# A change to a kernel

A Trainium2 kernel in Tile for eight cores. Each change is traced through the code before it is run; then its result is given, and at the end why.

## The inputs

From the reference program:

~~~python
kernel_name = 'mk_adj_preln_d2_adj_r2_700eb2'
~~~

The reference program's inputs, by name, type and shape, before any split over the cores:

~~~text
x: bfloat16 [6144, 128]
adj: bfloat16 [6144, 6144]
L0_gnn_u: bfloat16 [6144, 2]
L0_gnn_W1: bfloat16 [128, 128]
L0_gnn_b1: bfloat16 [128]
L0_gnn_W2: bfloat16 [128, 128]
L0_gnn_b2: bfloat16 [128]
L0_gnn_Wg: bfloat16 [256, 128]
L0_gnn_bg: bfloat16 [128]
L0_gnn_Wn: bfloat16 [128, 2]
L0_gnn_bn: bfloat16 [2]
L0_gnn_g_in: bfloat16 [128]
L0_gnn_b_in: bfloat16 [128]
L0_gnn_g_out: bfloat16 [128]
L0_gnn_b_out: bfloat16 [128]
L1_gnn_W: bfloat16 [128, 128]
L1_gnn_b: bfloat16 [128]
L1_gnn_a_s: bfloat16 [128, 1]
L1_gnn_a_r: bfloat16 [128, 1]
~~~

## The kernel

This version passes the check below. Lines that stand in the diff are not repeated here, as marked.

~~~python
from concourse import mybir
import concourse.bass as bass
A = mybir.AluOpType
F = mybir.ActivationFunctionType
BF = mybir.dt.bfloat16
F32 = mybir.dt.float32
R8 = ("core_a", "core_b", "hbm")
# ... lines 8 to 13 stand in the diff
    return ap.rearrange("(o d) -> o d", o=1)
def col(ap):
    return ap.rearrange("(d o) -> d o", o=1)
def kernel(tc, ins, outs):
    nc = tc.nc
# ... lines 19 to 313 stand in the diff
~~~

## The check

Each version is built for the chip and then run in the instruction-level simulator with its race detector on. The run must end, and the outputs must be finite and agree with the reference within bounds. A version can fail by a data race, a semaphore race, a deadlock, NaN or inf, wrong values, a read of memory that it has not written, or a refusal by the build. The simulator fills memory that was never written with NaN and refuses most reads of bytes that still belong to an earlier tile. Tile gives a tile its slot at its first write; tiles of one tag take their slots in the order in which the code first writes them, while other ready work may be reordered; a deadlock over slots is found when the kernel is built. The race detector takes semaphore waits and drains, with what follows from them, as order. Queue order serves between TensorE's matmuls and transposes, except in the row-tile case below; on another engine it does not order a compute instruction's write after an earlier compute instruction's read, whatever the distance. It also counts as data races, when nothing orders them, two engines on one PSUM bank and 32-partition quadrant, reads included; two matmuls from different row tiles of one tiling mode into one bank and quadrant; and two Pool instructions in which different Q7 cores both read or both write the same 16 partitions, the cores being counted from each operand's start partition. A wait on an engine's compute instruction covers its earlier compute instructions. Most reads of SBUF or PSUM bytes last written under another tensor's name are refused, padding included.

## Change 1, to the kernel above

~~~diff
--- before.py
+++ after.py
@@ -8,6 +8,7 @@
 NT = 6
 NJ = 48
 HW = 132
+NA = 4
 def input_shard_spec():
     return {"adj": (R8, None), "x": (R8, None), "L0_gnn_u": (R8, None)}
 def row(ap):
@@ -19,295 +20,365 @@
     V, S, T, G, SP = nc.vector, nc.scalar, nc.tensor, nc.gpsimd, nc.sync
     adj, out = ins["adj"], outs[0]
     groups = [list(range(8))]
-    natural = (0, 1)
-    with tc.sbuf_pool(name="const", bufs=1) as cp, tc.sbuf_pool(name="big", bufs=1) as big:
-        early = tc.sbuf_pool(name="early", bufs=1)
-        ea = early.__enter__()
-        def ct(shape, dt, name):
-            return ea.tile(shape, dt, name=name)
+    with tc.sbuf_pool(name="const", bufs=1) as cp, tc.sbuf_pool(name="big", bufs=1) as big, \
+            tc.sbuf_pool(name="ep", bufs=1) as ep, tc.sbuf_pool(name="l1", bufs=3) as l1:
         def kt(shape, dt, name):
             return cp.tile(shape, dt, name=name)
         AT = big.tile([128, NT, NJ, 128], BF, name="AT")
         NM = big.tile([128, NT, NJ, 128], BF, name="NM")
-        zall = big.tile([128, 8, NT, 128], BF, name="zall")
-        hall = big.tile([128, 8, NT, HW], BF, name="hall")
-        hmine = ct([128, NT, HW], BF, "hmine")
-        zmine = ct([128, NT, 128], BF, "zmine")
-        xb = ct([128, NT, 128], BF, "xb")
-        ub = ct([128, NT, 2], BF, "ub")
-        SP.dma_start(out=xb[:], in_=ins["x"][:, :].rearrange("(t p) d -> p t d", p=128))
-        S.dma_start(out=ub[:], in_=ins["L0_gnn_u"][:, :].rearrange("(t p) d -> p t d", p=128))
-        gin = ct([128, 128], BF, "gin")
-        bin_ = ct([128, 128], BF, "bin_")
-        gout = ct([128, 128], BF, "gout")
-        bout = ct([128, 128], BF, "bout")
-        S.dma_start(out=gin[:], in_=ins["L0_gnn_g_in"][:].partition_broadcast(128))
-        S.dma_start(out=bin_[:], in_=ins["L0_gnn_b_in"][:].partition_broadcast(128))
-        wn = ct([128, 2], BF, "wn")
-        S.dma_start(out=wn[:], in_=ins["L0_gnn_Wn"][:, :])
-        bnr = ct([128, 2], BF, "bnr")
-        S.dma_start(out=bnr[:], in_=ins["L0_gnn_bn"][:].partition_broadcast(128))
-        if True:
-            nats = []
-            for it in natural:
-                an = NM[:, 4 + it, :, :]
-                SP.dma_start(out=an, in_=adj[it * 128:(it + 1) * 128, :].rearrange("p (j q) -> p j q", q=128))
-                nats.append(an)
-            w1 = ct([128, 128], BF, "w1")
-            w2 = ct([128, 128], BF, "w2")
-            wg1 = ct([128, 128], BF, "wg1")
-            wg2 = ct([128, 128], BF, "wg2")
-            wl = ct([128, 128], BF, "wl")
-            asr = ct([128, 2], BF, "asr")
-            bl1 = ct([128, 1], BF, "bl1")
-            brow = ct([1, 4, 128], BF, "brow")
-            S.dma_start(out=w1[:], in_=ins["L0_gnn_W1"][:, :])
-            S.dma_start(out=w2[:], in_=ins["L0_gnn_W2"][:, :])
-            S.dma_start(out=wg1[:], in_=ins["L0_gnn_Wg"][0:128, :])
-            S.dma_start(out=wg2[:], in_=ins["L0_gnn_Wg"][128:256, :])
-            S.dma_start(out=wl[:], in_=ins["L1_gnn_W"][:, :])
-            S.dma_start(out=asr[:, 0:1], in_=ins["L1_gnn_a_r"][:, :])
-            S.dma_start(out=asr[:, 1:2], in_=ins["L1_gnn_a_s"][:, :])
-            S.dma_start(out=bl1[:], in_=col(ins["L1_gnn_b"][:]))
-            for k, nm in enumerate(("L0_gnn_b1", "L0_gnn_bg", "L0_gnn_b2", "L1_gnn_b")):
-                S.dma_start(out=brow[:, k, :], in_=row(ins[nm][:]))
-            S.dma_start(out=gout[:], in_=ins["L0_gnn_g_out"][:].partition_broadcast(128))
-            S.dma_start(out=bout[:], in_=ins["L0_gnn_b_out"][:].partition_broadcast(128))
-            ident = kt([128, 128], BF, "ident")
-            ones = kt([128, 128], BF, "ones")
-            mhalf = kt([128, NT], F32, "mhalf")
-            G.memset(ident[:], 0.0)
-            G.affine_select(out=ident[:], in_=ident[:], compare_op=A.not_equal, fill=1.0, base=0,
-                            pattern=[[-1, 128]], channel_multiplier=1)
-            G.memset(ones[:], 1.0)
-            G.memset(mhalf[:], -0.5)
-            zrow = kt([1, 512], BF, "zrow")
-            G.memset(zrow[:], 0.0)
-            with tc.psum_pool(name="pro", bufs=1) as pro, tc.psum_pool(name="ptr", bufs=2) as ptr, \
-                    tc.sbuf_pool(name="wk", bufs=1) as wk:
-                def rstd(dst, var_ap, n):
-                    V.tensor_scalar(out=dst, in0=var_ap, scalar1=1e-5, scalar2=None, op0=A.add)
-                    G.tensor_tensor(out=dst, in0=dst, in1=mhalf[:, 0:n], op=A.pow)
-                def stats(src, n, tag, pool):
-                    st = pool.tile([128, NT, 6], F32, name="st" + tag)
-                    mv = pool.tile([128, NT, 2], F32, name="mv" + tag)
-                    rs = pool.tile([128, NT], F32, name="rs" + tag)
-                    for t in range(n):
-                        V.bn_stats(out=st[:, t, :], in_=src[:, t, :])
-                    for t in range(n):
-                        V.bn_aggr(out=mv[:, t, :], in_=st[:, t, :])
-                    rstd(rs[:, 0:n], mv[:, 0:n, 1], n)
-                    return mv, rs
-                dwn = ct([128, 2, 128], BF, "dwn")
-                V.tensor_scalar(out=dwn[:, 0, :], in0=ident[:], scalar1=wn[:, 1:2], scalar2=None, op0=A.mult)
-                V.tensor_scalar(out=dwn[:, 1, :], in0=ident[:], scalar1=wn[:, 0:1], scalar2=-1.0, op0=A.mult, op1=A.mult)
-                pwd = pro.tile([128, 512], F32, name="pm")
-                T.matmul(pwd[:, 0:128], lhsT=ones[:], rhs=dwn[:, 0, :], start=True, stop=False)
-                T.matmul(pwd[:, 0:128], lhsT=ones[:], rhs=dwn[:, 1, :], start=False, stop=True)
-                wd = ct([128, 128], F32, "wd")
-                V.tensor_copy(out=wd[:], in_=pwd[:, 0:128])
-                uc = wk.tile([128, NT, 2], F32, name="uc")
-                V.tensor_scalar(out=uc[:], in0=ub[:], scalar1=1e-10, scalar2=1.0, op0=A.max, op1=A.min)
-                S.activation(out=uc[:], in_=uc[:], func=F.Ln)
-                V.tensor_scalar(out=uc[:], in0=uc[:], scalar1=-1.0, scalar2=1e-10, op0=A.mult, op1=A.add)
-                S.activation(out=uc[:], in_=uc[:], func=F.Ln)
-                gd = wk.tile([128, NT], F32, name="gd")
-                V.tensor_tensor(out=gd[:], in0=uc[:, :, 0], in1=uc[:, :, 1], op=A.subtract)
-                bnd = wk.tile([128, 1], F32, name="bnd")
-                V.tensor_tensor(out=bnd[:], in0=bnr[:, 1:2], in1=bnr[:, 0:1], op=A.subtract)
-                V.tensor_scalar(out=gd[:], in0=gd[:], scalar1=bnd[:], scalar2=None, op0=A.add)
-                mv1, rs1 = stats(xb, NT, "1", wk)
-                nm1 = wk.tile([128, NT], F32, name="nm1")
-                V.scalar_tensor_tensor(out=nm1[:], in0=mv1[:, :, 0], scalar=-1.0, in1=rs1[:], op0=A.mult, op1=A.mult)
-                h = ct([128, NT, 128], F32, "h")
-                for t in range(NT):
-                    S.activation(out=h[:, t, :], in_=xb[:, t, :], func=F.Relu, scale=rs1[:, t:t + 1], bias=nm1[:, t:t + 1])
-                mv2, rs2 = stats(h, NT, "2", wk)
-                xn = NM[:, 3, 0:12, :].bitcast(F32).rearrange("p (t a) b -> p t (a b)", a=2)
-                for t in range(NT):
-                    V.tensor_scalar(out=xn[:, t, :], in0=h[:, t, :], scalar1=mv2[:, t, 0:1], scalar2=rs2[:, t:t + 1],
-                                    op0=A.subtract, op1=A.mult)
-                V.tensor_tensor(out=xn, in0=xn, in1=gin[:, None, :].to_broadcast([128, NT, 128]), op=A.mult)
-                V.tensor_tensor(out=xn, in0=xn, in1=bin_[:, None, :].to_broadcast([128, NT, 128]), op=A.add)
-                lg = NM[:, 3, 12:24, :].bitcast(F32).rearrange("p (t a) b -> p t (a b)", a=2)
-                dl = wk.tile([128, NT], F32, name="dl")
-                V.tensor_tensor(out=lg, in0=xn, in1=wd[:, None, :].to_broadcast([128, NT, 128]), op=A.mult)
-                V.reduce_sum(out=dl[:], in_=lg, axis=mybir.AxisListType.X)
-                gate = ct([128, NT], F32, "gate")
-                V.tensor_tensor(out=dl[:], in0=dl[:], in1=gd[:], op=A.add)
-                V.tensor_scalar(out=gate[:], in0=dl[:], scalar1=0.0, scalar2=None, op0=A.is_gt)
-                for t in range(NT):
-                    V.tensor_scalar(out=zmine[:, t, :], in0=xn[:, t, :], scalar1=gate[:, t:t + 1], scalar2=None, op0=A.mult)
-                with tc.collective(replica_groups=groups, shared_outs=[zall[:]], sems=1) as cc:
-                    inc = cc.remote_dma_broadcast_einops(zall[:], zmine[:], remote_sem=cc.sems[0],
-                                                         repeat="R p t d -> S p R t d")
-                    cc.wait_inc(cc.sems[0], inc, acquire=[zall[:]])
-                xnb = NM[:, 3, 24:30, :]
-                S.copy(out=xnb, in_=xn)
-                xnT = ct([128, NT, 128], BF, "xnT")
-                pt = ptr.tile([128, 8, 128], BF, name="ptr")
-                for t in range(NT):
-                    T.transpose(pt[:, t, :], xnb[:, t, :], ident[:])
-                S.copy(out=xnT[:], in_=pt[:, 0:NT, :])
-                gdg = NM[:, 3, 30:36, :]
-                for t in range(NT):
-                    G.tensor_scalar(out=gdg[:, t, :], in0=ident[:], scalar1=gate[:, t:t + 1], scalar2=None, op0=A.mult)
-                gbc = ct([128, NT, 128], BF, "gbc")
-                for half in range(2):
-                    pg = pro.tile([128, 512], F32, name="pm")
-                    T.matmul(pg[:, 0:384], lhsT=ones[:], rhs=gdg[:, 3 * half:3 * half + 3, :], start=True, stop=True)
-                    S.copy(out=gbc[:, 3 * half:3 * half + 3, :], in_=pg[:, 0:384])
-                xres = ct([128, NT, 128], F32, "xres")
-                G.tensor_tensor(out=xres[:], in0=xb[:], in1=bout[:, None, :].to_broadcast([128, NT, 128]), op=A.add)
-                rhs1 = ct([128, 3, 128], BF, "rhs1")
-                rhs2 = ct([128, 3, 128], BF, "rhs2")
-                G.tensor_scalar(out=rhs1[:, 0, :], in0=w1[:], scalar1=0.5, scalar2=None, op0=A.mult)
-                G.tensor_copy(out=rhs1[:, 1, :], in_=wg1[:])
-                G.tensor_scalar(out=rhs1[:, 2, :], in0=w1[:], scalar1=0.5, scalar2=None, op0=A.mult)
-                G.tensor_scalar(out=rhs2[:, 0, :], in0=w2[:], scalar1=-0.5, scalar2=None, op0=A.mult)
-                G.tensor_copy(out=rhs2[:, 1, :], in_=wg2[:])
-                G.tensor_scalar(out=rhs2[:, 2, :], in0=w2[:], scalar1=0.5, scalar2=None, op0=A.mult)
-                rb1 = ct([1, 3, 128], BF, "rb1")
-                rb2 = ct([1, 3, 128], BF, "rb2")
-                G.tensor_scalar(out=rb1[:, 0, :], in0=brow[:, 0, :], scalar1=0.5, scalar2=None, op0=A.mult)
-                G.tensor_copy(out=rb1[:, 1, :], in_=brow[:, 1, :])
-                G.tensor_scalar(out=rb1[:, 2, :], in0=brow[:, 0, :], scalar1=0.5, scalar2=None, op0=A.mult)
-                G.tensor_scalar(out=rb2[:, 0, :], in0=brow[:, 2, :], scalar1=-0.5, scalar2=None, op0=A.mult)
-                G.memset(rb2[:, 1, :], 0.0)
-                G.tensor_scalar(out=rb2[:, 2, :], in0=brow[:, 2, :], scalar1=0.5, scalar2=None, op0=A.mult)
-                wcat = ct([128, HW], BF, "wcat")
-                wsb = ct([128, 128], BF, "wsb")
-                bcat = ct([1, HW], BF, "bcat")
-                bsb = ct([1, 128], BF, "bsb")
-                G.memset(wcat[:, 128:130], 0.0)
-                G.memset(bcat[:, 128:130], 1.0)
-                ptw = ptr.tile([128, 8, 128], BF, name="ptr")
-                T.transpose(ptw[:, 0, :], wl[:], ident[:])
-                V.tensor_copy(out=wcat[:, 0:128], in_=ptw[:, 0, :])
-                pa = pro.tile([128, 512], F32, name="pm")
-                T.matmul(pa[:, 0:2], lhsT=wl[:], rhs=asr[:], start=True, stop=True)
-                V.tensor_copy(out=wcat[:, 130:132], in_=pa[:, 0:2])
-                V.tensor_copy(out=wsb[:], in_=pa[:, 1:2].to_broadcast([128, 128]))
-                pb = pro.tile([128, 512], F32, name="pm")
-                T.matmul(pb[0:1, 0:2], lhsT=bl1[:], rhs=asr[:], start=True, stop=True)
-                G.tensor_copy(out=bcat[:, 0:128], in_=brow[:, 3, :])
-                V.tensor_copy(out=bcat[:, 130:132], in_=pb[0:1, 0:2])
-                V.tensor_copy(out=bsb[:], in_=pb[0:1, 1:2].to_broadcast([1, 128]))
-                for it, an in zip(natural, nats):
-                    for b in range(6):
-                        pt = ptr.tile([128, 8, 128], BF, name="ptr")
-                        for k in range(8):
-                            T.transpose(pt[:, k, :], an[:, b * 8 + k, :], ident[:])
-                        if b % 2:
-                            S.copy(out=AT[:, it, b * 8:b * 8 + 8, :], in_=pt[:])
-                        else:
-                            V.tensor_copy(out=AT[:, it, b * 8:b * 8 + 8, :], in_=pt[:])
-        for it in range(NT):
-            if it not in natural:
-                SP.dma_start_transpose(out=AT[:, it, :, :], in_=adj[it * 128:(it + 1) * 128, :])
-        for it in range(NT):
-            V.tensor_scalar(out=NM[:, it, :, :], in0=AT[:, it, :, :], scalar1=0.0, scalar2=-1.0, op0=A.is_gt, op1=A.add)
+        zall = big.tile([128, 8 * NT * 128], BF, name="zall")
+        zv = zall[:].rearrange("p (r t d) -> p r t d", r=8, t=NT)
+        hall = [big.tile([128, 8, NA, HW], BF, name="hallA"), big.tile([128, 8, NT - NA, HW], BF, name="hallB")]
+        hmine = kt([128, NT, HW], BF, "hmine")
+        zmine = kt([128, NT, 128], BF, "zmine")
+        scr = NM[:, 2:4, :, :].rearrange("p a j q -> p (a j q)")
+        pos = [0]
+        def sc(dims, dt):
+            n = 1
+            for d in dims:
+                n *= d
+            w = n * (2 if dt == F32 else 1)
+            ap = scr[:, pos[0]:pos[0] + w]
+            pos[0] += w
+            assert pos[0] <= 2 * NJ * 128
+            if dt == F32:
+                ap = ap.bitcast(F32)
+            if len(dims) == 2:
+                ap = ap.rearrange("p (a b) -> p a b", a=dims[0])
+            return ap
+        xb = sc([NT, 128], BF)
+        ub = kt([128, NT, 2], BF, "ub")
+        gin = sc([128], BF)
+        bin_ = sc([128], BF)
+        wnb = sc([128, 2], BF)
+        bnr = kt([128, 2], BF, "bnr")
+        SP.dma_start(out=xb, in_=ins["x"][:, :].rearrange("(t p) d -> p t d", p=128))
+        SP.dma_start(out=ub[:], in_=ins["L0_gnn_u"][:, :].rearrange("(t p) d -> p t d", p=128))
+        SP.dma_start(out=wnb, in_=ins["L0_gnn_Wn"][:, :].partition_broadcast(128))
+        SP.dma_start(out=gin, in_=ins["L0_gnn_g_in"][:].partition_broadcast(128))
+        SP.dma_start(out=bin_, in_=ins["L0_gnn_b_in"][:].partition_broadcast(128))
+        SP.dma_start(out=bnr[:], in_=ins["L0_gnn_bn"][:].partition_broadcast(128))
+        w1 = sc([128], BF)
+        SP.dma_start(out=w1, in_=ins["L0_gnn_W1"][:, :])
+        an = [NM[:, 4, :, :], NM[:, 5, :, :]]
+        SP.dma_start(out=an[0], in_=adj[0:128, :].rearrange("p (j q) -> p j q", q=128))
+        w2 = sc([128], BF)
+        wg = sc([2, 128], BF)
+        wl = sc([128], BF)
+        asr = kt([128, 2], BF, "asr")
+        bl1 = kt([128, 1], BF, "bl1")
+        brow = kt([1, 4, 128], BF, "brow")
+        gout = kt([128, 128], BF, "gout")
+        bout = sc([128], BF)
+        SP.dma_start(out=w2, in_=ins["L0_gnn_W2"][:, :])
+        SP.dma_start(out=wg, in_=ins["L0_gnn_Wg"][:, :].rearrange("(k p) d -> p k d", p=128))
+        SP.dma_start(out=wl, in_=ins["L1_gnn_W"][:, :])
+        SP.dma_start(out=asr[:, 0:1], in_=ins["L1_gnn_a_r"][:, :])
+        SP.dma_start(out=asr[:, 1:2], in_=ins["L1_gnn_a_s"][:, :])
+        SP.dma_start(out=bl1[:], in_=col(ins["L1_gnn_b"][:]))
+        SP.dma_start(out=gout[:], in_=ins["L0_gnn_g_out"][:].partition_broadcast(128))
+        SP.dma_start(out=an[1], in_=adj[128:256, :].rearrange("p (j q) -> p j q", q=128))
+        SP.dma_start(out=bout, in_=ins["L0_gnn_b_out"][:].partition_broadcast(128))
+        for k, nm in enumerate(("L0_gnn_b1", "L0_gnn_bg", "L0_gnn_b2", "L1_gnn_b")):
+            SP.dma_start(out=brow[:, k, :], in_=row(ins[nm][:]))
+        ident = kt([128, 128], BF, "ident")
+        ones = kt([128, 128], BF, "ones")
+        mhalf = kt([128, NT], F32, "mhalf")
+        zrow = kt([1, 400], BF, "zrow")
+        G.memset(mhalf[:], -0.5)
+        G.memset(ident[:], 0.0)
+        G.affine_select(out=ident[:], in_=ident[:], compare_op=A.not_equal, fill=1.0, base=0,
+                        pattern=[[-1, 128]], channel_multiplier=1)
+        G.memset(ones[:], 1.0)
+        G.memset(zrow[:], 0.0)
+        G.memset(hmine[:, :, 131:132], 0.0)
+        pv_ = tc.psum_pool(name="pv", bufs=2)
+        pv = pv_.__enter__()
+        pe_ = tc.psum_pool(name="pe", bufs=2)
+        pe = pe_.__enter__()
+        ph_ = tc.psum_pool(name="ph", bufs=1)
+        ph = ph_.__enter__()
+        def rstd(dst, var_ap, n):
+            V.tensor_scalar(out=dst, in0=var_ap, scalar1=1e-5, scalar2=None, op0=A.add)
+            G.tensor_tensor(out=dst, in0=dst, in1=mhalf[:, 0:n], op=A.pow)
+        def stats(src, n, st, mv, rs):
+            for t in range(n):
+                V.bn_stats(out=st[:, t, :], in_=src[:, t, :])
+            for t in range(n):
+                V.bn_aggr(out=mv[:, t, :], in_=st[:, t, :])
+            rstd(rs, mv[:, 0:n, 1], n)
+        wk = lambda n, shape: kt([128] + shape, F32, n)
+        uc = wk("uc", [NT, 2])
+        gd = wk("gd", [NT])
+        cb = wk("cb", [4])
+        st1, mv1, rs1, nm1 = wk("st1", [NT, 6]), wk("mv1", [NT, 2]), wk("rs1", [NT]), wk("nm1", [NT])
+        st2, mv2, rs2 = wk("st2", [NT, 6]), wk("mv2", [NT, 2]), wk("rs2", [NT])
+        dot, gate = wk("dot", [NT]), wk("gate", [NT])
+        gateb = kt([128, NT], BF, "gateb")
+        h = sc([NT, 128], F32)
+        hb = kt([128, NT, 128], BF, "hb")
+        xn = sc([NT, 128], BF)
+        wd = sc([128], F32)
+        wdg = sc([128], F32)
+        junk = sc([128], F32)
+        V.tensor_scalar(out=uc[:], in0=ub[:], scalar1=1e-10, scalar2=1.0, op0=A.max, op1=A.min)
+        S.activation(out=uc[:], in_=uc[:], func=F.Ln)
+        V.tensor_scalar(out=uc[:], in0=uc[:], scalar1=-1.0, scalar2=1e-10, op0=A.mult, op1=A.add)
+        S.activation(out=uc[:], in_=uc[:], func=F.Ln)
+        hv = [slice(0, 3), slice(3, 6)]
+        for s_ in hv:
+            stats(xb[:, s_, :], 3, st1[:, s_, :], mv1[:, s_, :], rs1[:, s_])
+        V.tensor_tensor(out=wd, in0=wnb[:, :, 1], in1=wnb[:, :, 0], op=A.subtract)
+        V.scalar_tensor_tensor(out=wdg, in0=wd, scalar=1.0, in1=gin, op0=A.mult, op1=A.mult, accum_out=cb[:, 0:1])
+        V.scalar_tensor_tensor(out=junk, in0=wd, scalar=1.0, in1=bin_, op0=A.mult, op1=A.mult, accum_out=cb[:, 1:2])
+        for s_ in hv:
+            V.scalar_tensor_tensor(out=nm1[:, s_], in0=mv1[:, s_, 0], scalar=-1.0, in1=rs1[:, s_], op0=A.mult, op1=A.mult)
+            for t in range(s_.start, s_.stop):
+                S.activation(out=h[:, t, :], in_=xb[:, t, :], func=F.Relu, scale=rs1[:, t:t + 1], bias=nm1[:, t:t + 1])
+        V.tensor_tensor(out=gd[:], in0=uc[:, :, 1], in1=uc[:, :, 0], op=A.subtract)
+        V.tensor_tensor(out=cb[:, 2:3], in0=bnr[:, 0:1], in1=bnr[:, 1:2], op=A.subtract)
+        V.tensor_tensor(out=cb[:, 2:3], in0=cb[:, 2:3], in1=cb[:, 1:2], op=A.subtract)
+        V.tensor_scalar(out=gd[:], in0=gd[:], scalar1=cb[:, 2:3], scalar2=None, op0=A.add)
+        V.tensor_scalar(out=cb[:, 3:4], in0=cb[:, 0:1], scalar1=-1.0, scalar2=None, op0=A.mult)
+        for s_ in hv:
+            stats(h[:, s_, :], 3, st2[:, s_, :], mv2[:, s_, :], rs2[:, s_])
+            for t in range(s_.start, s_.stop):
+                V.scalar_tensor_tensor(out=junk, in0=h[:, t, :], scalar=1.0, in1=wdg, op0=A.mult, op1=A.mult,
+                                       accum_out=dot[:, t:t + 1])
+            V.scalar_tensor_tensor(out=dot[:, s_], in0=mv2[:, s_, 0], scalar=cb[:, 3:4], in1=dot[:, s_],
+                                   op0=A.mult, op1=A.add)
+        for s_ in hv:
+            V.tensor_tensor(out=dot[:, s_], in0=dot[:, s_], in1=rs2[:, s_], op=A.mult)
+            V.tensor_tensor(out=gate[:, s_], in0=dot[:, s_], in1=gd[:, s_], op=A.is_gt)
+            for t in range(s_.start, s_.stop):
+                V.tensor_scalar(out=xn[:, t, :], in0=h[:, t, :], scalar1=mv2[:, t, 0:1], scalar2=rs2[:, t:t + 1],
+                                op0=A.subtract, op1=A.mult)
+            V.tensor_tensor(out=xn[:, s_, :], in0=xn[:, s_, :], in1=gin[:, None, :].to_broadcast([128, 3, 128]), op=A.mult)
+            V.tensor_tensor(out=xn[:, s_, :], in0=xn[:, s_, :], in1=bin_[:, None, :].to_broadcast([128, 3, 128]), op=A.add)
+            for t in range(s_.start, s_.stop):
+                V.tensor_scalar(out=zmine[:, t, :], in0=xn[:, t, :], scalar1=gate[:, t:t + 1], scalar2=None, op0=A.mult)
+        with tc.collective(replica_groups=groups, shared_outs=[zall[:]], sems=1) as cc:
+            inc = cc.remote_dma_broadcast_einops(zv, zmine[:], remote_sem=cc.sems[0],
+                                                 repeat="R p t d -> S p R t d")
+            cc.wait_inc(cc.sems[0], inc, acquire=[zall[:]])
+        for it in range(2, NT):
+            SP.dma_start_transpose(out=AT[:, it, :, :], in_=adj[it * 128:(it + 1) * 128, :])
+        rhs1 = kt([128, 3, 128], BF, "rhs1")
+        rhs2 = kt([128, 3, 128], BF, "rhs2")
+        rb = kt([1, 3, 128], BF, "rb")
+        wcat = kt([128, 130], BF, "wcat")
+        wsb = kt([128, 128], BF, "wsb")
+        bcat = kt([1, 130], BF, "bcat")
+        sb0 = kt([128, 1], F32, "sb0")
+        xnT = kt([128, NT, 128], BF, "xnT")
+        gbc = kt([128, NT, 128], BF, "gbc")
         x1 = kt([128, NT, 128], F32, "x1")
+        G.tensor_scalar(out=rhs1[:, 0, :], in0=w1, scalar1=0.5, scalar2=None, op0=A.mult)
+        G.tensor_scalar(out=rhs2[:, 0, :], in0=w2, scalar1=-0.5, scalar2=None, op0=A.mult)
+        G.tensor_copy(out=rhs1[:, 1, :], in_=wg[:, 0, :])
+        G.tensor_copy(out=rhs2[:, 1, :], in_=wg[:, 1, :])
+        G.tensor_copy(out=rhs1[:, 2, :], in_=rhs1[:, 0, :])
+        G.tensor_scalar(out=rhs2[:, 2, :], in0=rhs2[:, 0, :], scalar1=-1.0, scalar2=None, op0=A.mult)
+        G.tensor_tensor(out=x1[:], in0=xb, in1=bout[:, None, :].to_broadcast([128, NT, 128]), op=A.add)
+        G.tensor_tensor(out=rb[:, 0, :], in0=brow[:, 0, :], in1=brow[:, 2, :], op=A.subtract)
+        G.tensor_scalar(out=rb[:, 0, :], in0=rb[:, 0, :], scalar1=0.5, scalar2=None, op0=A.mult)
+        G.tensor_copy(out=rb[:, 1, :], in_=brow[:, 1, :])
+        G.tensor_tensor(out=rb[:, 2, :], in0=brow[:, 0, :], in1=brow[:, 2, :], op=A.add)
+        G.tensor_scalar(out=rb[:, 2, :], in0=rb[:, 2, :], scalar1=0.5, scalar2=None, op0=A.mult)
+        G.memset(wcat[:, 128:129], 0.0)
+        G.memset(bcat[:, 128:129], 1.0)
+        G.tensor_copy(out=bcat[:, 0:128], in_=brow[:, 3, :])
+        S.copy(out=hb[:], in_=h)
+        G.tensor_copy(out=gateb[:], in_=gate[:])
+        with tc.psum_pool(name="ptr", bufs=2) as ptr:
+            pt = ptr.tile([128, 8, 128], BF, name="ptr")
+            for t in range(NT):
+                T.transpose(pt[:, t, :], xn[:, t, :], ident[:])
+            T.transpose(pt[:, 6, :], wl, ident[:])
+            V.tensor_copy(out=xnT[:], in_=pt[:, 0:NT, :])
+            V.tensor_copy(out=wcat[:, 0:128], in_=pt[:, 6, :])
+            for half in range(2):
+                pg = pe.tile([128, 384], F32, name="pq")
+                for t in range(3):
+                    T.matmul(pg[:, t * 128:(t + 1) * 128], lhsT=gateb[:, 3 * half + t:3 * half + t + 1].to_broadcast([128, 128]),
+                             rhs=ident[:], start=True, stop=True)
+                S.copy(out=gbc[:, 3 * half:3 * half + 3, :], in_=pg[:])
+            pa = pe.tile([128, 384], F32, name="pq")
+            T.matmul(pa[:, 0:2], lhsT=wl, rhs=asr[:], start=True, stop=True)
+            T.matmul(pa[:, 2:3], lhsT=bl1[:].to_broadcast([128, 128]), rhs=asr[:, 1:2], start=True, stop=True)
+            T.matmul(pa[0:1, 4:5], lhsT=bl1[:], rhs=asr[:, 0:1], start=True, stop=True)
+            S.copy(out=wcat[:, 129:130], in_=pa[:, 0:1])
+            S.copy(out=wsb[:], in_=pa[:, 1:2].to_broadcast([128, 128]))
+            S.copy(out=sb0[:], in_=pa[:, 2:3])
+            S.copy(out=bcat[:, 129:130], in_=pa[0:1, 4:5])
+            for it in range(2):
+                for b in range(6):
+                    pt = ptr.tile([128, 8, 128], BF, name="ptr")
+                    for k in range(8):
+                        T.transpose(pt[:, k, :], an[it][:, b * 8 + k, :], ident[:])
+                    if b % 2:
+                        S.copy(out=AT[:, it, b * 8:b * 8 + 8, :], in_=pt[:])
+                    else:
+                        V.tensor_copy(out=AT[:, it, b * 8:b * 8 + 8, :], in_=pt[:])
+        pacc_ = tc.psum_pool(name="pacc", bufs=1)
+        pacc = pacc_.__enter__()
         sbc = kt([128, NT, 128], BF, "sbc")
         s025 = kt([128, NT, 128], BF, "s025")
-        with tc.psum_pool(name="pv", bufs=2) as pv, tc.psum_pool(name="pe", bufs=1) as pe, \
-                tc.psum_pool(name="ph", bufs=1) as ph, tc.sbuf_pool(name="ep", bufs=1) as ep:
-            for g in range(2):
-                i0 = 3 * g
-                sl = slice(i0, i0 + 3)
-                v2 = pv.tile([128, 3, 128], F32, name="v2")
-                for t in range(3):
+        stf, mvf, rsf = wk("stf", [2, 6]), wk("mvf", [2, 2]), wk("rsf", [2])
+        stg, mvg, rsg, nmg = wk("stg", [2, 6]), wk("mvg", [2, 2]), wk("rsg", [2]), wk("nmg", [2])
+        def negmask(it):
+            for q in range(3):
+                js = slice(16 * q, 16 * q + 16)
+                V.tensor_scalar(out=NM[:, it, js, :], in0=AT[:, it, js, :], scalar1=0.0, scalar2=-1.0, op0=A.is_gt, op1=A.add)
+        def layer0(i0, split):
+            sl = slice(i0, i0 + 2)
+            v2 = pv.tile([128, 2, 128], F32, name="v2")
+            if split:
+                for t in range(2):
                     for j in range(NJ):
-                        T.matmul(v2[:, t, :], lhsT=zall[:, j // NT, j % NT, :], rhs=AT[:, i0 + t, j, :],
+                        T.matmul(v2[:, t, :], lhsT=zv[:, j // NT, j % NT, :], rhs=AT[:, i0 + t, j, :],
                                  start=(j == 0), stop=(j == NJ - 1))
-                v2b = ep.tile([128, 3, 128], BF, name="v2b")
-                V.tensor_tensor(out=v2b[:], in0=v2[:], in1=gbc[:, sl, :], op=A.mult)
-                pq = pe.tile([128, 3, 512], F32, name="pq")
-                for t in range(3):
-                    T.matmul(pq[:, t, 0:384], lhsT=ones[0:1, :], rhs=rb1[:], start=True, stop=False)
-                    T.matmul(pq[:, t, 0:384], lhsT=ones[0:1, :], rhs=rb2[:], start=False, stop=False)
-                    T.matmul(pq[:, t, 0:384], lhsT=xnT[:, i0 + t, :], rhs=rhs1[:], start=False, stop=False)
-                    T.matmul(pq[:, t, 0:384], lhsT=v2b[:, t, :], rhs=rhs2[:], start=False, stop=True)
-                th = ep.tile([128, 3, 128], F32, name="th")
-                S.activation(out=th[:], in_=pq[:, :, 128:256], func=F.Tanh, scale=0.5)
-                f = ep.tile([128, 3, 128], F32, name="f")
-                V.tensor_tensor(out=f[:], in0=th[:], in1=pq[:, :, 0:128], op=A.mult)
-                V.tensor_tensor(out=f[:], in0=f[:], in1=pq[:, :, 256:384], op=A.add)
-                V.tensor_tensor(out=f[:], in0=f[:], in1=h[:, sl, :], op=A.add)
-                mv, rs = stats(f, 3, "f", ep)
-                y = ep.tile([128, 3, 128], F32, name="y")
-                for t in range(3):
-                    V.tensor_scalar(out=y[:, t, :], in0=f[:, t, :], scalar1=mv[:, t, 0:1], scalar2=rs[:, t:t + 1],
-                                    op0=A.subtract, op1=A.mult)
-                V.tensor_tensor(out=y[:], in0=y[:], in1=gout[:, None, :].to_broadcast([128, 3, 128]), op=A.mult)
-                V.tensor_tensor(out=x1[:, sl, :], in0=y[:], in1=xres[:, sl, :], op=A.add)
-                mv3, rs3 = stats(x1[:, sl, :], 3, "g", ep)
-                nm3 = ep.tile([128, 3], F32, name="nm3")
-                V.scalar_tensor_tensor(out=nm3[:], in0=mv3[:, 0:3, 0], scalar=-1.0, in1=rs3[:, 0:3], op0=A.mult, op1=A.mult)
-                h1 = ep.tile([128, 3, 128], BF, name="h1")
-                for t in range(3):
-                    S.activation(out=h1[:, t, :], in_=x1[:, i0 + t, :], func=F.Relu, scale=rs3[:, t:t + 1], bias=nm3[:, t:t + 1])
-                pht = ph.tile([128, 3, 128], BF, name="pht")
-                for t in range(3):
-                    T.transpose(pht[:, t, :], h1[:, t, :], ident[:])
-                h1T = ep.tile([128, 3, 128], BF, name="h1T")
-                V.tensor_copy(out=h1T[:], in_=pht[:])
-                phh = ph.tile([128, 3, HW], F32, name="phh")
-                for t in range(3):
-                    T.matmul(phh[:, t, :], lhsT=ones[0:1, :], rhs=bcat[:], start=True, stop=False)
-                    T.matmul(phh[:, t, :], lhsT=h1T[:, t, :], rhs=wcat[:], start=False, stop=True)
-                S.copy(out=hmine[:, sl, 0:130], in_=phh[:, :, 0:130])
-                V.tensor_copy(out=hmine[:, sl, 130:131], in_=phh[:, :, 130:131])
-                V.tensor_tensor(out=hmine[:, sl, 131:132], in0=phh[:, :, 130:131], in1=hmine[:, sl, 130:131], op=A.subtract)
-                phs = pe.tile([128, 3, 128], F32, name="phs")
-                T.matmul(phs[:], lhsT=wsb[:], rhs=h1T[:], start=True, stop=False)
-                for t in range(3):
-                    T.matmul(phs[:, t, :], lhsT=bsb[:], rhs=ones[0:1, :], start=False, stop=(t == 2))
-                S.copy(out=sbc[:, sl, :], in_=phs[:])
-            V.tensor_scalar(out=s025[:], in0=sbc[:], scalar1=0.25, scalar2=None, op0=A.mult)
-        with tc.collective(replica_groups=groups, shared_outs=[hall[:]], sems=1) as cc:
-            inc = cc.remote_dma_broadcast_einops(hall[:], hmine[:], remote_sem=cc.sems[0],
-                                                 repeat="R p t d -> S p R t d")
-            cc.wait_inc(cc.sems[0], inc, acquire=[hall[:]])
-        early.__exit__(None, None, None)
-        rneg = kt([128, 8, NT], F32, "rneg")
-        rpos = kt([128, 8, NT], F32, "rpos")
-        V.tensor_tensor(out=rpos[:], in0=hall[:, :, :, 130], in1=hall[:, :, :, 131], op=A.add)
-        V.tensor_scalar(out=rneg[:], in0=rpos[:], scalar1=-1.0, scalar2=None, op0=A.mult)
-        V.tensor_scalar(out=rpos[:], in0=rpos[:], scalar1=1.25, scalar2=None, op0=A.mult)
-        omine = kt([128, NT, 128], BF, "omine")
-        oall = zall
-        CH = 2
-        with tc.psum_pool(name="pacc", bufs=1) as pacc, tc.sbuf_pool(name="l1", bufs=2) as l1:
-            acc = [pacc.tile([128, 3, 129], F32, name="acc%d" % g) for g in range(2)]
-            for g in range(2):
-                T.matmul(acc[g][:], lhsT=zrow[:, 0:128], rhs=zrow[:, 0:387], start=True, stop=False, skip_group_check=True)
-            for c in range(NJ // CH):
-                m = l1.tile([128, NT, CH, 128], BF, name="m")
-                for k in range(CH):
-                    j = c * CH + k
-                    eng = G
-                    eng.tensor_scalar(out=m[:, :, k, :], in0=sbc[:], scalar1=rneg[:, j // NT, j % NT:j % NT + 1],
-                                      scalar2=rpos[:, j // NT, j % NT:j % NT + 1], op0=A.max, op1=A.add)
-                V.tensor_tensor(out=m[:], in0=m[:], in1=s025[:, :, None, :].to_broadcast([128, NT, CH, 128]), op=A.add)
-                V.tensor_tensor(out=m[:], in0=m[:], in1=AT[:, :, c * CH:(c + 1) * CH, :], op=A.mult)
-                p = l1.tile([128, NT, CH, 128], BF, name="p")
-                S.activation(out=p[:], in_=m[:], func=F.Exp, scale=0.8)
-                for k in range(CH):
-                    j = c * CH + k
-                    rhs = hall[:, j // NT, j % NT, 0:129]
-                    for t in range(NT):
-                        T.matmul(acc[t // 3][:, t % 3, :], lhsT=p[:, t, k, :], rhs=rhs, start=False, stop=False, skip_group_check=True)
-                        T.matmul(acc[t // 3][:, t % 3, :], lhsT=NM[:, t, j, :], rhs=rhs, start=False,
-                                 stop=(j == NJ - 1), skip_group_check=True)
-            for g in range(2):
-                rd = l1.tile([128, 3], F32, name="rd")
-                V.reciprocal(out=rd[:], in_=acc[g][:, :, 128])
-                for t in range(3):
-                    V.scalar_tensor_tensor(out=omine[:, 3 * g + t, :], in0=acc[g][:, t, 0:128], scalar=rd[:, t:t + 1],
-                                           in1=x1[:, 3 * g + t, :], op0=A.mult, op1=A.add)
-        with tc.collective(replica_groups=groups, shared_outs=[oall[:]], sems=1) as cc:
-            inc = cc.remote_dma_broadcast_einops(oall[:], omine[:], remote_sem=cc.sems[0],
-                                                 repeat="R p t d -> S p R t d")
-            cc.wait_inc(cc.sems[0], inc, acquire=[oall[:]])
-        SP.dma_start(out=out[:, :].rearrange("(r t p) d -> p r t d", r=8, p=128), in_=oall[:])
+            else:
+                for j in range(NJ):
+                    T.matmul(v2[:], lhsT=zv[:, j // NT, j % NT, :], rhs=AT[:, i0:i0 + 2, j, :],
+                             start=(j == 0), stop=(j == NJ - 1))
+            v2b = ep.tile([128, 2, 128], BF, name="v2b")
+            V.tensor_tensor(out=v2b[:], in0=v2[:], in1=gbc[:, sl, :], op=A.mult)
+            th = ep.tile([128, 2, 128], F32, name="th")
+            f = ep.tile([128, 2, 128], F32, name="f")
+            pqs = []
+            for t in range(2):
+                pq = pe.tile([128, 384], F32, name="pq")
+                pqs.append(pq)
+                T.matmul(pq[:], lhsT=ones[0:1, :], rhs=rb[:], start=True, stop=False)
+                T.matmul(pq[:, 256:384], lhsT=ident[:], rhs=hb[:, i0 + t, :], start=False, stop=False)
+                T.matmul(pq[:], lhsT=xnT[:, i0 + t, :], rhs=rhs1[:], start=False, stop=False)
+            for t in range(2):
+                T.matmul(pqs[t][:], lhsT=v2b[:, t, :], rhs=rhs2[:], start=False, stop=True)
+            for t in range(2):
+                S.activation(out=th[:, t, :], in_=pqs[t][:, 128:256], func=F.Tanh, scale=0.5)
+                V.tensor_tensor(out=f[:, t, :], in0=th[:, t, :], in1=pqs[t][:, 0:128], op=A.mult)
+                V.tensor_tensor(out=f[:, t, :], in0=f[:, t, :], in1=pqs[t][:, 256:384], op=A.add)
+            stats(f, 2, stf, mvf, rsf[:])
+            y = ep.tile([128, 2, 128], F32, name="y")
+            for t in range(2):
+                V.tensor_scalar(out=y[:, t, :], in0=f[:, t, :], scalar1=mvf[:, t, 0:1], scalar2=rsf[:, t:t + 1],
+                                op0=A.subtract, op1=A.mult)
+            V.tensor_tensor(out=y[:], in0=y[:], in1=gout[:, None, :].to_broadcast([128, 2, 128]), op=A.mult)
+            V.tensor_tensor(out=x1[:, sl, :], in0=y[:], in1=x1[:, sl, :], op=A.add)
+            stats(x1[:, sl, :], 2, stg, mvg, rsg[:])
+            V.scalar_tensor_tensor(out=nmg[:], in0=mvg[:, :, 0], scalar=-1.0, in1=rsg[:], op0=A.mult, op1=A.mult)
+            h1 = ep.tile([128, 2, 128], BF, name="h1")
+            for t in range(2):
+                S.activation(out=h1[:, t, :], in_=x1[:, i0 + t, :], func=F.Relu, scale=rsg[:, t:t + 1], bias=nmg[:, t:t + 1])
+            pht = ph.tile([128, 512], F32, name="pht")
+            hT = pht[:, 256:384].bitcast(BF).rearrange("p (t d) -> p t d", t=2)
+            for t in range(2):
+                T.transpose(hT[:, t, :], h1[:, t, :], ident[:])
+            h1T = ep.tile([128, 2, 128], BF, name="h1T")
+            V.tensor_copy(out=h1T[:], in_=hT)
+            phh = ph.tile([128, 2, 130], F32, name="phh")
+            for t in range(2):
+                T.matmul(phh[:, t, :], lhsT=ones[0:1, :], rhs=bcat[:], start=True, stop=False)
+                T.matmul(phh[:, t, :], lhsT=h1T[:, t, :], rhs=wcat[:], start=False, stop=True)
+            T.matmul(pht[:, 0:256], lhsT=wsb[:], rhs=h1T[:], start=True, stop=True)
+            S.copy(out=hmine[:, sl, 0:130], in_=phh[:])
+            V.tensor_tensor(out=hmine[:, sl, 130:131], in0=phh[:, :, 129:130], in1=hmine[:, sl, 129:130], op=A.subtract)
+            S.activation(out=sbc[:, sl, :], in_=pht[:, 0:256].rearrange("p (t d) -> p t d", t=2), func=F.Identity, bias=sb0[:])
+            V.tensor_scalar(out=s025[:, sl, :], in0=sbc[:, sl, :], scalar1=0.25, scalar2=None, op0=A.mult)
+        def exchange(dst, src):
+            with tc.collective(replica_groups=groups, shared_outs=[dst], sems=1) as cc:
+                inc = cc.remote_dma_broadcast_einops(dst, src, remote_sem=cc.sems[0], repeat="R p t d -> S p R t d")
+                cc.wait_inc(cc.sems[0], inc, acquire=[dst])
+        rneg = [kt([128, 8, NA], F32, "rnegA"), kt([128, 8, NT - NA], F32, "rnegB")]
+        rpos = [kt([128, 8, NA], F32, "rposA"), kt([128, 8, NT - NA], F32, "rposB")]
+        def rvec(g):
+            V.tensor_tensor(out=rpos[g][:], in0=hall[g][:, :, :, 129], in1=hall[g][:, :, :, 130], op=A.add)
+            V.tensor_scalar(out=rneg[g][:], in0=rpos[g][:], scalar1=-1.0, scalar2=None, op0=A.mult)
+            V.tensor_scalar(out=rpos[g][:], in0=rpos[g][:], scalar1=1.25, scalar2=None, op0=A.mult)
+        acc = [pacc.tile([128, 3, 129], F32, name="acc%d" % g) for g in range(2)]
+        for g in range(2):
+            T.matmul(acc[g][:], lhsT=zrow[:, 0:128], rhs=zrow[:, 0:387], start=True, stop=False, skip_group_check=True)
+        cnt = [0]
+        def chunk(g, r, t0, nj, i0, ni, last):
+            m = l1.tile([128, 1024], BF, name="m")
+            p = l1.tile([128, 1024], BF, name="p")
+            mv = m[:].rearrange("p (a b q) -> p a b q", a=ni, b=nj)
+            pv4 = p[:].rearrange("p (a b q) -> p a b q", a=ni, b=nj)
+            sl = slice(i0, i0 + ni)
+            ga = NA * g
+            j0 = r * NT + ga + t0
+            for k in range(nj):
+                V.tensor_scalar(out=mv[:, :, k, :], in0=sbc[:, sl, :], scalar1=rneg[g][:, r, t0 + k:t0 + k + 1],
+                                scalar2=rpos[g][:, r, t0 + k:t0 + k + 1], op0=A.max, op1=A.add)
+            eng = V if cnt[0] % 11 in (3, 7, 10) else G
+            cnt[0] += 1
+            eng.tensor_tensor(out=mv, in0=mv, in1=s025[:, sl, None, :].to_broadcast([128, ni, nj, 128]), op=A.add)
+            V.tensor_tensor(out=mv, in0=mv, in1=AT[:, sl, j0:j0 + nj, :], op=A.mult)
+            S.activation(out=p[:], in_=m[:], func=F.Exp, scale=0.8)
+            for k in range(nj):
+                rhs = hall[g][:, r, t0 + k, 0:129]
+                for a in range(ni):
+                    t = i0 + a
+                    T.matmul(acc[t // 3][:, t % 3, :], lhsT=pv4[:, a, k, :], rhs=rhs, start=False, stop=False, skip_group_check=True)
+                    T.matmul(acc[t // 3][:, t % 3, :], lhsT=NM[:, t, j0 + k, :], rhs=rhs, start=False,
+                             stop=last and k == nj - 1, skip_group_check=True)
+        omine = zmine
+        rd = wk("rd", [NT])
+        def finish(i0, ni, dst):
+            for t in range(i0, i0 + ni):
+                V.reciprocal(out=rd[:, t:t + 1], in_=acc[t // 3][:, t % 3, 128:129])
+                V.scalar_tensor_tensor(out=omine[:, t, :], in0=acc[t // 3][:, t % 3, 0:128], scalar=rd[:, t:t + 1],
+                                       in1=x1[:, t, :], op0=A.mult, op1=A.add)
+            ov = dst.rearrange("p (r t d) -> p r t d", r=8, t=ni)
+            exchange(ov, omine[:, i0:i0 + ni, :])
+            orow = out[:, :].rearrange("(r t p) d -> p r t d", r=8, p=128)
+            for t in range(ni):
+                SP.dma_start(out=orow[:, :, i0 + t, :], in_=ov[:, :, t, :])
+        layer0(0, False)
+        negmask(0)
+        negmask(1)
+        layer0(2, False)
+        negmask(2)
+        negmask(3)
+        exchange(hall[0][:], hmine[:, 0:NA, :])
+        layer0(4, True)
+        negmask(4)
+        negmask(5)
+        rvec(0)
+        exchange(hall[1][:], hmine[:, NA:NT, :])
+        for r in range(8):
+            for t0 in (0, 2):
+                chunk(0, r, t0, 2, 0, NA, False)
+        rvec(1)
+        for r in range(8):
+            chunk(1, r, 0, 2, 0, NA, r == 7)
+        finish(0, NA, zall[:, 0:8 * NA * 128])
+        for r in range(8):
+            chunk(0, r, 0, 4, NA, 2, False)
+        for r in range(0, 8, 2):
+            chunk2 = (r, r + 1)
+            m = l1.tile([128, 1024], BF, name="m")
+            p = l1.tile([128, 1024], BF, name="p")
+            sl = slice(NA, NT)
+            mv5 = m[:].rearrange("p (r a b q) -> p r a b q", r=2, a=2, b=2)
+            pv5 = p[:].rearrange("p (r a b q) -> p r a b q", r=2, a=2, b=2)
+            for ri, rr in enumerate(chunk2):
+                for k in range(2):
+                    V.tensor_scalar(out=mv5[:, ri, :, k, :], in0=sbc[:, sl, :], scalar1=rneg[1][:, rr, k:k + 1],
+                                    scalar2=rpos[1][:, rr, k:k + 1], op0=A.max, op1=A.add)
+                G.tensor_tensor(out=mv5[:, ri], in0=mv5[:, ri],
+                                in1=s025[:, sl, None, :].to_broadcast([128, 2, 2, 128]), op=A.add)
+                V.tensor_tensor(out=mv5[:, ri], in0=mv5[:, ri], in1=AT[:, sl, rr * NT + NA:rr * NT + NT, :], op=A.mult)
+            S.activation(out=p[:], in_=m[:], func=F.Exp, scale=0.8)
+            for ri, rr in enumerate(chunk2):
+                for k in range(2):
+                    rhs = hall[1][:, rr, k, 0:129]
+                    for a in range(2):
+                        t = NA + a
+                        T.matmul(acc[1][:, t % 3, :], lhsT=pv5[:, ri, a, k, :], rhs=rhs, start=False, stop=False, skip_group_check=True)
+                        T.matmul(acc[1][:, t % 3, :], lhsT=NM[:, t, rr * NT + NA + k, :], rhs=rhs, start=False,
+                                 stop=(rr == 7 and k == 1), skip_group_check=True)
+        finish(NA, 2, zall[:, 8 * NA * 128:8 * NT * 128])
+        for c in (pacc_, ph_, pe_, pv_):
+            c.__exit__(None, None, None)
~~~

### Trace

1. Hunks in order.
 - `NA = 4` splits the 6 row tiles into 4 and 2.
 - `early` goes. `zall` becomes flat with view `zv`; `hall` becomes two tiles; `sc` carves scratch from `NM[:, 2:4]`; loads move to SP.
 - Prologue: gate is computed from `h` through `accum_out`; `xn` is BF; `gateb`, `hb`, `rb`, 130-column `wcat`/`bcat` and `sb0` are new.
 - PSUM pools: `pv` 2, `pe` 2, `ph` 2 tags, `ptr` 2, then `pacc` 2.
 - `layer0` takes two tiles per call; `negmask` is per tile; `hmine` is sent in two collectives.
 - Layer 1: `chunk` works on 1024-column `m`/`p`, `l1` bufs 3; `finish` sends and stores twice, with `omine = zmine`.

2. SBUF space, per partition. `AT` and `NM` take 73728 each, `zall` 12288, `hall` 8448 + 4224: 172416. In `cp`, the large tiles are hmine 1600, zmine 1536, brow 1024, gout/ident/ones/wsb 1024, zrow 800, hb 1536, rhs1/rhs2/rb 2304, xnT 1536, gbc 1536, x1 3072, sbc/s025 3072, rneg/rpos 384, giving 19424; wcat and bcat 576 padded to 32 bytes; the small tiles about 1280. That is 21280. `l1` is 2 × 3 × 2048 = 12288; `ep` is 512+1024+1024+1024+512+512 = 4608. The sum is 210592 against about 208 KiB usable in the Trainium skill's SBUF page. It fits with about 2,200 bytes left.

3. PSUM banks. pv 2 + pe 2 + pht 1 + phh 1 + ptr 2 = 8; `ptr` closes before `pacc` opens with 2, again 8. `v2` is 1024 B, `pq` 1536, `phh` 1040, `acc` 1548, `pht` 2048. All are one bank each. The pools close in reverse order of opening.

4. Is scratch overwritten while still needed? `sc` hands out: xb 768, gin 128, bin 128, wnb 256, w1 128, w2 128, wg 256, wl 128, bout 128, h 1536, xn 768, then three F32 rows at 256 each; total 5120 of 12288, and every F32 piece starts at an even BF offset. All readers (among them `S.copy(out=hb[:], in_=h)`, the `xn` and `wl` transposes, `pa`, the Pool copies into rhs1/rhs2/x1) are written before `negmask(2)`. `layer0` reads only `hb`, `xnT`, `gbc`, `x1`, `gout`. Tile orders the WAR on the one tensor `NM`. `negmask(4)` likewise follows the `an[it]` transposes. Closed.

5. Gate algebra. Old: gate = xn·wd + (uc0−uc1) + (bn1−bn0) > 0. New: xn·wd = rs·(Σh·wdg − mean·Σwdg) + Σwd·b_in. `gd` = uc1−uc0 + bn0−bn1 − cb1, and `dot*rs2 > gd` is the same inequality; cb[3] = −Σwdg. The sums are F32. `wnb[:, :, 1]` subtracts matching columns. `xn` is rounded to BF three times but no longer decides the gate. This rests on `accum_out` being a sum over the free dim; no printed line contradicts that.

6. Broadcast lhsT. `gateb[:, ...].to_broadcast([128,128])` with `rhs=ident` gives out[m,n] = gate[n], the wanted row. `bl1` broadcast gives bl1·a_s on all partitions, read as `sb0`. A step of zero lies in the column-step range the tensor-engine page gives for fast weight load. The three `start=True` matmuls in `pg` and in `pa` clear bits only; each is complete in itself, so nothing is lost.

7. `layer0`, i0 = 0. One matmul chain of 48 writes 256 columns from `AT[:, 0:2, j, :]`. For i0 = 4 with `split`, t = 0 finishes 48 steps before t = 1 starts in the same bank; its bits are cleared but its sum is finished. `pq` starts over all 384 columns, adds `hb` in 256:384, then `rhs1`, then `rhs2`. `rb` equals the old rb1+rb2: 0.5(b1−b2), bg, 0.5(b1+b2); `rhs2[:, 2]` = +0.5·w2. Two `pq` slots serve two tiles; both are released by V and S before the next call's first write. No slot cycle.

8. `pht` mixes a BF transpose in columns 256:384 with an F32 matmul in 0:256. Does the later `start=True` destroy `hT`? It clears bits only, and needs `h1T`, which is copied from `hT` beforehand. 128 F32 columns hold 256 BF elements, pairs aligned. Write and read use the same `hT` view. Closed by `V.tensor_copy(out=h1T[:], in_=hT)`.

9. Message columns. `wcat[:,128]`=0 and `bcat[:,128]`=1 give the ones column; 129 is a_r; 130 is the rounding remainder written by V; 131 is memset by Pool. All 132 columns of `hmine` are written before the send. `rvec` adds 129 and 130, consistent.

10. Exchanges. A sends `hmine[:, 0:4]` while `layer0(4)` writes `hmine[:, 4:6]`: disjoint. Destinations are separate tiles. All cores trace the same collective order, so no crossed wait is visible. `dma_start_transpose` stays serialized against collectives by Tile. Reuse of `zall` for output: its readers are the layer-0 matmuls, earlier in the code, and the collective declares `shared_outs=[dst]`, as the replaced final collective did with `zall`. `omine = zmine` is written long after the first send; the source read is an operand of that send.

11. `chunk`. For (0, r, 0, 2, 0, 4): a=4, b=2, 1024 columns, j0 = 6r; t0=2 gives 6r+2. For g=1: j0 = 6r+4. Rows 4, 5: (0, r, 0, 4, 4, 2) covers 6r..6r+3; the paired loop covers 6rr+4 and 6rr+5. Every (t, j) pair occurs once: 8·6 = 48 j per t. `m` and `p` are written over all 1024 columns; three slots, each released after its exp or its matmuls.

12. Early read of `acc[1]`. `finish(0, 4)` reads t = 3 in `acc[1]` while t = 4, 5 are still to accumulate in that bank. t = 3's last matmul is chunk(1, 7). The PSUM page allows a synchronised mid-group read; Tile serializes same-bank accesses by two engines, so no collision. Later matmuls have no `start`, so bits stay set from the zeroing matmul, whose 387 columns fit `zrow`'s 400. `skip_group_check=True` is on every one of these matmuls.

13. Output. `dst` slices 0:4096 and 4096:6144 match 8·4·128 and 8·2·128; six stores cover t = 0..5 of `out`.

14. Weighing. No certain fault was found. The riskiest new access is the `finish(0, NA, ...)` read of `acc[1]` amid accumulation, closed by the bank-level dependency and the single `start` in the zeroing loop. Lesser risks are the SBUF margin of about 2,200 bytes, the sliced shared destination and the extra BF rounding. The forecast is a pass.

Verdict before the run: it passes the check (chance of passing: 76 in 100).

### Result

The version passed the check.

## Why change 1 passed

A near version read memory that it had not written, or went out of bounds:

~~~text
concourse.bass_interp.WorkerFailure: Worker process crashed during simulation: 3 (exit code 1), 4 (exit code 1), 5 (exit code 1), 6 (exit code 1), 7 (exit code 1), 8 (exit code 1)
Worker 3 raised RuntimeError: Attempt to read data for sbuf tensor hmine_111 (id: 11) accessed memory that's partially uninitialized
(The other workers' errors are in this exception's `raised`, and on stderr.)
~~~

From that version to this one:

~~~diff
--- before.py
+++ after.py
@@ -92,4 +92,5 @@
         G.memset(ones[:], 1.0)
         G.memset(zrow[:], 0.0)
+        G.memset(hmine[:, :, 131:132], 0.0)
         pv_ = tc.psum_pool(name="pv", bufs=2)
         pv = pv_.__enter__()
~~~

The riskiest place is column 131 of `hmine`. The tile has `HW` = 132 columns. `layer0` writes only `hmine[:, sl, 0:130]` and `hmine[:, sl, 130:131]`, while both exchanges send whole rows: `exchange(hall[0][:], hmine[:, 0:NA, :])` and `exchange(hall[1][:], hmine[:, NA:NT, :])`. The push reads all 132 columns. `G.memset(hmine[:, :, 131:132], 0.0)` supplies the last column for all six tiles, under the same tile name and before the first send; Tile orders the send after it.

The near version lacks exactly that line. Its message, "sbuf tensor hmine_111 ... partially uninitialized", names the tile; that the reader is the send is likely, since the message does not name the instruction, but only the sends read column 131 of `hmine`. The rule comes from the check: a send like this one may not read never-written memory, even when nothing uses the value, as here, where layer 1 reads columns 0:129 and `rvec` reads 129 and 130.

The earlier kernel was protected by the removed line `V.tensor_tensor(out=hmine[:, sl, 131:132], ...)`, which held a remainder there. The change moved the remainder to column 130 and left 131 without a writer but for the memset. On a chip the missing line would only send unused bytes (not run).

The trace in hindsight. Step 9 decided it: "131 is memset by Pool. All 132 columns of `hmine` are written before the send." The weighing in step 14 instead called the `acc[1]` read the riskiest access and did not list column 131.

One sentence of step 4 is false as written: `layer0` does not read only `hb`, `xnT`, `gbc`, `x1` and `gout`, but also `zv`, `AT`, `rb`, `rhs1`, `rhs2`, `wcat` and others; none of them lies in the scratch, so the step's conclusion stands. No other false step was found. Recounted: the SBUF sum of step 2 for the large tiles, 172416, `l1` 12288 and `ep` 4608 hold, as do the 8 PSUM banks and 48 column blocks per tile.

Step 5 rested on an assumed meaning of `accum_out`; the pass settles it for the simulator, with the space margin and the BF rounding.

To carry over. When a change narrows which columns of a tile are written but still sends the whole tile, list a writer for every column, unused padding included, before the first send.
